# Two transformer layers: gated linear attention, latent attention, cross attention, routed experts

A Trainium2 kernel in raw Bass, and a series of changes to it. Each change is traced through the code, then its result is given.

The kernel runs two layers over 16 tiles of 128 tokens, in four quads of four tiles, with one instruction stream per engine and named semaphores as the only order between streams. Layer 0 uses gated linear attention and layer 1 latent attention; in both, each quad then does cross attention and a router. After its quads, each layer sorts the tokens into 24 slots of 128 rows, and the experts run six turns of four slots. Constants and weights sit in the SBUF tensors cst and wts, each split at `C_LATE` or `W_LATE` into an early load (consts_in, weights_in) and a late load (late_in). The expert weights of layer 0 arrive under w_in at the start, and those of layer 1 are loaded once y_ps shows that the 24 slots of layer 0 are done.

## The inputs

The reference program's inputs, by name, type and shape:

~~~text
x: float32 [8, 256, 128]
ctx_2048: float32 [8, 256, 256]
mask_BxS2_fk1: float32 [8, 256]
mask_BxS2_ik0: int32 [8, 256]
L0_attn_Wq: float32 [128, 64]
L0_attn_Wk: float32 [128, 64]
L0_attn_Wv: float32 [128, 128]
L0_attn_Wg: float32 [128, 128]
L0_attn_Wgk1: float32 [128, 16]
L0_attn_Wgk2: float32 [16, 64]
L0_attn_bgk2: float32 [64]
L0_attn_norm_w: float32 [16]
L0_attn_Wo: float32 [128, 128]
L0_xattn_W_src: float32 [256, 256]
L0_xattn_b_src: float32 [256]
L0_xattn_W_tgt: float32 [128, 128]
L0_xattn_b_tgt: float32 [128]
L0_xattn_W_out: float32 [128, 256]
L0_xattn_b_out: float32 [128]
L0_ffn_router_w: float32 [128, 8]
L0_ffn_router_b: float32 [8]
L0_ffn_w1: float32 [8, 128, 1024]
L0_ffn_w2: float32 [8, 512, 128]
L1_attn_W_DQ: float32 [128, 32]
L1_attn_W_UQ: float32 [32, 128]
L1_attn_W_QR: float32 [32, 64]
L1_attn_W_DKV: float32 [128, 32]
L1_attn_W_UK: float32 [32, 128]
L1_attn_W_UV: float32 [32, 128]
L1_attn_W_KR: float32 [128, 4]
L1_attn_W_O: float32 [128, 128]
L1_xattn_b: float32 [1]
L1_ffn_w_gate: float32 [128, 8]
L1_ffn_b_gate: float32 [8]
L1_ffn_W1: float32 [8, 128, 512]
L1_ffn_b1: float32 [8, 512]
L1_ffn_W2: float32 [8, 512, 128]
L1_ffn_b2: float32 [8, 128]
~~~

## The kernel

This version passes the check below. Parts that the changes do not touch are left out, as marked.

~~~python
import numpy as np
import concourse.bass as bass
from concourse import mybir
from contextlib import ExitStack
FP32 = mybir.dt.float32
BF16 = mybir.dt.bfloat16
I32 = mybir.dt.int32
U32 = mybir.dt.uint32
ALU = mybir.AluOpType
ACT = mybir.ActivationFunctionType
AX = mybir.AxisListType
B, T, D, DC = 8, 256, 128, 256
P = 128
TILES = B * T // P
QT = 4
QN = QT * P
QUADS = TILES // QT
QB = QN // T
CHUNK = 64
GH, DK, DV = 8, 8, 16
XH, XD = 8, 16
STRIP = 32
XG = XH // 4
Q_PARTS = (0, 0, 0, None, 1, 1, 2)
K_PARTS = (0, 1, 2, None, 0, 1, 0)
SLOT_ROWS = len(Q_PARTS) * XD
ROW_BIAS = 3 * XD
ROW_MAX = ROW_BIAS + 1
MH, MD, MR, ML = 16, 8, 4, 32
MG = MH // 4
EXP, F = 8, 512
SLOTS = 24
EPS = 1e-5
LN_EXP, SILU = "natural_log_exp_and_others", "silu_and_others"
BIG = 1e30
CLIP = 80.0
X_COLS, M_COLS = D + XH, D + MH
CONST_PLAN = [("ident", 128), ("chunk_mask", 128), ("tri", 128), ("ones", 128), ("head_mask", 8),
              ("block_mask", 128), ("reset", 512), ("x_sel", XG * X_COLS), ("iota8", 8),
              ("iota8m", 8), ("slot_iota", SLOTS), ("scan_reset", 128), ("neg_half", 32), ("eps", 32),
              ("tile_starts", TILES), ("q_one", 1), ("k_ones", 1),
              ("clip_mask", 128), ("lat_rope", 256), ("q_rope", 256), ("m_sel", MG * M_COLS), ("sel_rope", MG * 128)]
WEIGHT_PLAN = [("wq", 128), ("wk", 128), ("wv", 128), ("wg", 128), ("wgk1", 128), ("wgk2", 128), ("bgk", 1),
               ("norm_w", 16), ("wo", 128), ("x_q", 128), ("x_k", 2 * 128), ("x_v", 2 * 128),
               ("x_qb", 1), ("x_kb", 1), ("x_vb", 128), ("x_out", 2 * 128), ("x_ob", 128),
               ("r0_w", EXP), ("r0_b", EXP), ("m_lat", 128), ("m_qr", 128), ("m_q", MG * 128),
               ("m_k", MG * 128), ("m_v", 128), ("m_o", 128), ("x1_b", 1), ("r1_w", EXP), ("r1_b", EXP),
               ("b1", EXP * 4), ("b2", EXP * D)]
def columns(plan):
    at, out = 0, {}
    for name, n in plan:
        out[name] = (at, n)
        at += n
    return out, at
CC, CN = columns(CONST_PLAN)
WC, WN = columns(WEIGHT_PLAN)
C_LATE, W_LATE = CC["clip_mask"][0], WC["m_lat"][0]
def build(nc, A):
    ctx = ExitStack()
    with ctx:
        def sb(name, shape, dt=FP32):
            return ctx.enter_context(nc.sbuf_tensor(name, shape, dt))
        sems = {}
        def S(name):
            if name not in sems:
                sems[name] = ctx.enter_context(nc.semaphore(name))
            return sems[name]
        cst = sb("cst", [P, CN])
        wts = sb("wts", [P, WN])
        def C(name, rows=P, r0=0):
            a, n = CC[name]
            return cst[r0:r0 + rows, a:a + n]
        def W(name, rows=P, r0=0):
            a, n = WC[name]
            return wts[r0:r0 + rows, a:a + n]
        x_all = sb("x_all", [P, TILES, D])
        xn_all = sb("xn_all", [P, TILES, D])
        xq = sb("xq", [P, QT, D])
        xn = sb("xn", [P, QT, D])
        xnT = sb("xnT", [P, QN])
        unused = sb("unused", [P, 1])
        stats = sb("stats", [P, QT, 6])
# ... lines 83 to 96 left out
        rs = sb("rs", [P, QT * GH])
        oT = sb("oT", [P, QN])
        ctxT = sb("ctxT", [P, 2, QN])
        mask_row = sb("mask_row", [P, B * T])
# ... lines 101 to 162 left out
        ps = ctx.enter_context(nc.psum_tensor("ps", [P, 8, 512], FP32))
        def bank(b, rows=P, r0=0):
            return ps[r0:r0 + rows, b, :]
        ident = C("ident")
        block = ctx.enter_context(nc.Block())
        def tri3(ap, k):
            return ap.rearrange("p (a b) -> p a b", a=k)
        def dve_wait(v, sem, value):
            v.wait_ge(sem, value)
            v.memset(unused[0:1, 0:1], 0.0)
# ... lines 173 to 189 left out
        def pe_ln(pe, n, b):
            for j in range(QT):
                pe.wait_ge(S("ln_xn"), n * QT + j + 1)
                i = pe.transpose(bank(b)[:, j * P:(j + 1) * P], xn[:, j, :], ident)
            i.then_inc(S("ln_xnT_ps"), 1)
        def act_ln(a, n, b):
            a.wait_ge(S("ln_xnT_ps"), n + 1)
            a.activation(xnT[:, :], bank(b), ACT.Copy).then_inc(S("ln_xnT"), 1)
# ... lines 198 to 275 left out
        def chunks(ap, odd):
            return ap.rearrange("p (j c t) -> p j c t", c=2, t=CHUNK)[:, :, odd, :]
# ... lines 278 to 314 left out
        def dve_gla(v, n):
# ... lines 316 to 320 left out
            v.wait_ge(S("gk"), n + 1)
            v.tensor_tensor_scan(cum, C("reset"), negz, 0.0, ALU.mult, ALU.add).then_inc(S("cum"), 1)
            v.wait_ge(S("eb"), n + 1)
            v.wait_ge(S("q_ps"), n + 1)
# ... lines 325 to 386 left out
        def pool_gla(g, n):
            g.wait_ge(S("qe"), n + 1)
            for j in range(QT):
                if j >= 2:
                    g.wait_ge(S("sc_ps"), n * QT + j - 1)
                g.tensor_tensor(qe_bd[:, j % 2, :, :],
                                qe[:, j, :].unsqueeze(1).broadcast_to([P, GH, CHUNK]),
                                C("head_mask").unsqueeze(2).broadcast_to([P, GH, CHUNK]), ALU.mult)\
                 .then_inc(S("qe_bd"), 1)
            g.wait_ge(S("silu"), n + 1)
            g4 = gate[:, :, :].rearrange("p a (h d) -> p (a h) d", d=DV)
            g.tensor_tensor(g4, g4, W("norm_w").unsqueeze(1).broadcast_to([P, QT * GH, DV]), ALU.mult)\
             .then_inc(S("gw"), 1)
            for b in range(QB):
# ... lines 401 to 405 left out
        UB = XH // 2
        UX = QB * UB
        def unit(e):
            return e // UB, 2 * (e % UB)
        ORDER = [("M", 0), ("M", 1), ("M", 2), ("M", 3), ("N", 0), ("M", 4), ("M", 5), ("E", 0), ("M", 6),
                 ("E", 1), ("M", 7), ("E", 2), ("N", 1), ("E", 3), ("E", 4), ("E", 5), ("E", 6), ("E", 7)]
        SCORES = [k for k in ORDER if k[0] != "N"]
        def pair(kind, e):
            return 2 * (SCORES.index((kind, e)) % 3)
        PACK_BANKS = {"k": (2, 4, 6, 7, 2, 4, 6, 7), "q": (6, 7, 4, 5, 6, 7, 6, 7)}
        def pe_project(pe, n):
            pe.wait_ge(S("ctx_in"), 16 * (n + 1))
            for half in range(2):
                i = pe.matmul(bank(3), W("x_k")[:, half * P:(half + 1) * P], ctxT[:, half, :],
                              start=(half == 0), stop=(half == 1))
            i.then_inc(S("xk_ps"), 1)
            for j in range(QT):
                o = bank(5)[:, j * P:(j + 1) * P]
                for half in range(2):
                    pe.matmul(o, ctxT[:, half, j * P:(j + 1) * P], W("x_v")[:, half * P:(half + 1) * P],
                              start=(half == 0), stop=False)
                i = pe.matmul(o, C("ones"), W("x_vb"), start=False, stop=True)
            i.then_inc(S("xv_ps"), 1)
        def pe_pack(pe, side, n, h):
            banks = PACK_BANKS[side]
            if h == 0:
                pe.wait_ge(S(side + "_part2"), n + 1)
            if banks[h] in banks[:h]:
                last = max(k for k in range(h) if banks[k] == banks[h])
                pe.wait_ge(S(side + "_slots"), XH * n + last + 1)
            if side == "q":
                for part, (lo, rows) in enumerate(((0, 64), (64, 32), (96, 16))):
                    i = pe.matmul(bank(banks[h], rows, lo), sel_qp[:, h, lo:lo + rows], q_parts[:, part, :],
                                  start=True, stop=True)
            else:
                for part in range(3):
                    i = pe.matmul(bank(banks[h]), sel_kp[:, part, h, :], k_parts[:, part, :],
                                  start=(part == 0), stop=(part == 2))
            i.then_inc(S(side + "_slots_ps"), 1)
        def pe_keys(pe, n):
            for h in range(XH):
                pe_pack(pe, "k", n, h)
        def pe_xattn(pe, n, layer):
# ... lines 449 to 505 left out
            def to_tokens(b):
                pe.wait_ge(S("xo"), QB * n + b + 1)
                for t in range(2):
                    for g in range(XG):
                        i = pe.matmul(bank(2 + b)[:, t * X_COLS:(t + 1) * X_COLS],
                                      on[b][:, g * T + t * P:g * T + (t + 1) * P],
                                      C("x_sel")[:, g * X_COLS:(g + 1) * X_COLS], start=(g == 0), stop=(g == XG - 1))
                i.then_inc(S("x_tokens"), 1)
            for h in range(4):
# ... lines 515 to 530 left out
            if layer == 0:
                for b in range(QB):
                    pe.wait_ge(S("xon"), QB * n + b + 1)
                    for t in range(2):
                        i = pe.transpose(bank(4 + b)[:, t * P:(t + 1) * P], gate[:, 2 * b + t, :], ident)
                    i.then_inc(S("xoT_ps"), 1)
                for b in range(QB):
                    pe.wait_ge(S("xoT"), QB * n + b + 1)
                    for t in range(2):
                        o, j = bank(b)[:, t * P:(t + 1) * P], 2 * b + t
                        pe.matmul(o, xnT[:, j * P:(j + 1) * P], W("x_out")[:, 0:P], start=True, stop=False)
                        pe.matmul(o, oT[:, j * P:(j + 1) * P], W("x_out")[:, P:2 * P], start=False, stop=False)
                        i = pe.matmul(o, C("ones"), W("x_ob"), start=False, stop=True)
                    i.then_inc(S("xout_ps"), 1)
        def act_parts(a, side, n, src, scale, ready, count):
            parts = q_parts if side == "q" else k_parts
            a.wait_ge(S(ready), count)
            a.activation(parts[:, 0, :], src, ACT.Copy, scale=scale).then_inc(S(side + "_part0"), 1)
            a.wait_ge(S(side + "_rest"), n + 1)
            a.activation(parts[:, 1, :], rest[side], ACT.Copy).then_inc(S(side + "_part1"), 1)
        def dve_rest(v, side, n, src, scale):
            parts = q_parts if side == "q" else k_parts
            v.wait_ge(S(side + "_part0"), n + 1)
            v.scalar_tensor_tensor(rest[side], src, scale, parts[:, 0, :], ALU.mult, ALU.subtract)\
             .then_inc(S(side + "_rest"), 1)
# ... lines 556 to 561 left out
        def act_slots(a, side, n, layer):
            out, ones = (qs, "q_one") if side == "q" else (ks[layer], "k_ones")
            for h in range(XH):
                a.wait_ge(S(side + "_slots_ps"), XH * n + h + 1)
                a.activation(out[0:SLOT_ROWS, h, :], bank(PACK_BANKS[side][h], SLOT_ROWS), ACT.Identity,
                             bias=C(ones, SLOT_ROWS)).then_inc(S(side + "_slots"), 1)
        def act_key_part(a, part, n, q, layer):
            if part == 1:
                a.wait_ge(S("k_rest"), n + 1)
                a.activation(k_parts[:, 1, :], rest["k"], ACT.Copy).then_inc(S("k_part1"), 1)
                return
            if layer == 0:
                a.wait_ge(S("kf"), n + 1)
            else:
                a.wait_ge(S("k_in"), 16 * (q + 1))
            a.activation(k_parts[:, 0, :], kf if layer == 0 else ctxT[:, 0, :], ACT.Copy)\
             .then_inc(S("k_part0"), 1)
        def dve_keys(v, n, q):
            v.wait_ge(S("xk_ps"), n + 1)
            v.scalar_tensor_tensor(kf, bank(3), W("x_kb"), mask_row[:, bass.ds(q * QN, QN)], ALU.add, ALU.mult)\
             .then_inc(S("kf"), 1)
        def dve_values(v, n, q):
# ... lines 584 to 587 left out
        def pool_key_parts(g, n, q):
            g.wait_ge(S("k_part0"), n + 1)
            g.tensor_tensor(rest["k"], ctxT[:, 0, :], k_parts[:, 0, :], ALU.subtract).then_inc(S("k_rest"), 1)
            g.wait_ge(S("k_rest"), n + 1)
            g.wait_ge(S("k_part1"), n + 1)
            g.tensor_tensor(k_parts[:, 2, :], rest["k"], k_parts[:, 1, :], ALU.subtract)\
             .then_inc(S("k_part2"), 1)
        def act_xattn(a, n, q, layer):
            MX = QB * MH // 2
# ... lines 597 to 629 left out
        def dve_xattn(v, n, q, layer):
# ... lines 631 to 642 left out
            STEPS = 4 + layer
# ... lines 644 to 669 left out
            for b in range(QB):
                t = slice(2 * b, 2 * b + 2)
                v.wait_ge(S("x_tokens"), QB * n + b + 1)
                o = bank(2 + b)[:, 0:2 * X_COLS].rearrange("p (t c) -> p t c", t=2)
                v.reciprocal(rden[:, t, 0:XH], o[:, :, D:X_COLS]).then_inc(S("xden"), 1)
                v.wait_ge(S("xden"), QB * n + b + 1)
                v.tensor_tensor(gate[:, t, :].rearrange("p t (h d) -> p t h d", h=XH),
                                o[:, :, 0:D].rearrange("p t (h d) -> p t h d", h=XH),
                                rden[:, t, 0:XH].unsqueeze(3).broadcast_to([P, 2, XH, XD]), ALU.mult)\
                 .then_inc(S("xon"), 1)
            for b in range(QB):
                xb = xq[:, 2 * b:2 * b + 2, :]
                if layer == 0:
                    v.wait_ge(S("xout_ps"), QB * n + b + 1)
                    v.tensor_tensor(xb, xb, bank(b)[:, 0:T].rearrange("p (a d) -> p a d", a=2), ALU.add)\
                     .then_inc(S("x2"), 1)
                else:
                    v.wait_ge(S("xon"), QB * n + b + 1)
                    v.tensor_tensor(xb, xb, gate[:, 2 * b:2 * b + 2, :], ALU.add).then_inc(S("x2"), 1)
            v.wait_ge(S("x2"), QB * (n + 1))
        def sp_xattn(sp, n, q, layer):
            sp.wait_ge(S("k_slots"), XH * (n + 1))
            sp.dma_start(ks[layer][ROW_BIAS:ROW_BIAS + 1, :, :],
                         mask_bias[:, bass.ds(q * QN, QN)].unsqueeze(1).broadcast_to([1, XH, QN]))\
              .then_inc(S("mask_row_in"), 16)
            for b in range(QB):
                sp.wait_ge(S("nm_rows"), QB * n + b + 1)
                for part in range(3):
                    sp.dma_start(qs[ROW_MAX + part:ROW_MAX + part + 1, :, b * T:(b + 1) * T],
                                 nm_rows[part * XH:(part + 1) * XH, b * T:(b + 1) * T]).then_inc(S("max_in"), 16)
        MU = MH // 2
        MX = QB * MU
        p_part = [pT[:, c // 2, c % 2 * 512:(c % 2 + 1) * 512] for c in range(4)]
        m_on = [xo0, xo1] + [pT[:, 0, c * 512:(c + 1) * 512] for c in range(2)]
        M_RING = 4
        key_ring = w2[:, 0:M_RING * 2 * T].rearrange("p (u j t) -> p u j t", u=M_RING, j=2)
        def m_head(u, jj):
            hp = u % MU
            return u // MU, hp // 2, STRIP * (2 * (hp % 2) + jj)
        def m_pair(u):
            return 2 * (u % 2)
        def m_bank(b, g):
            return 4 + 2 * b + g // 2
        def pe_mla(pe, n):
            pe.wait_ge(S("ln_xnT"), 3 * (n + QUADS) + 1)
            pe.matmul(bank(1), W("m_lat"), xnT[:, :], start=True, stop=True).then_inc(S("lat_ps"), 1)
            pe.wait_ge(S("lat"), n + 1)
            pe.matmul(bank(2), W("m_qr"), lat[:, :], start=True, stop=True).then_inc(S("qr_ps"), 1)
            kb, qb = (3, 4, 6, 7), (0, 1, 2, 3)
            for g in range(MG):
                pe.matmul(bank(kb[g]), W("m_k")[:, g * P:(g + 1) * P], lat[:, :], start=True, stop=True)\
                  .then_inc(S("mk_ps"), 1)
            for j in range(QT):
                i = pe.matmul(bank(5)[:, j * P:(j + 1) * P], lat[:, j * P:(j + 1) * P], W("m_v"),
                              start=True, stop=True)
            i.then_inc(S("mv_ps"), 1)
            pe.wait_ge(S("tq"), n + 1)
            for g in range(MG):
                if g == MG - 1:
                    pe.wait_ge(S("mka"), MG * n + 1)
                pe.matmul(bank(qb[g]), W("m_q")[:, g * P:(g + 1) * P], lat[:, :], start=True, stop=False)
                pe.matmul(bank(qb[g]), C("sel_rope")[:, g * P:(g + 1) * P], tq[:, :], start=False, stop=True)\
                  .then_inc(S("mq_ps"), 1)
            def scores(u):
                b, hp = u // MU, u % MU
                if u == 0:
                    pe.wait_ge(S("mqa"), MG * (n + 1))
                    pe.wait_ge(S("mka"), MG * (n + 1))
                    pe.wait_ge(S("mva"), n + 1)
                if u >= 2:
# ... lines 740 to 749 left out
            def values(u):
                b, hp = u // MU, u % MU
                pe.wait_ge(S("mp"), MX * n + u + 1)
                for jj in range(2):
                    r, g = STRIP * (2 * (hp % 2) + jj), hp // 2
                    o = bank(m_bank(b, g), STRIP, r)[:, g % 2 * T:(g % 2 + 1) * T]
                    p = pT[:, u % 3, jj * 512:jj * 512 + 3 * P]
                    pe.matmul(o, vm[:, 2 * b, 2 * hp + jj, :], p[:, 0:T], start=True, stop=False,
                              skip_group_check=True)
                    i = pe.matmul(o[:, P:T], vm[:, 2 * b + 1, 2 * hp + jj, :], p[:, T:T + P], start=False,
# ... lines 760 to 788 left out
        def act_mla(a, n):
            kb = (3, 4, 6, 7)
            for g in range(MG):
                a.wait_ge(S("mk_ps"), MG * n + g + 1)
                a.activation(ka[:, g, :], bank(kb[g]), ACT.Copy).then_inc(S("mka"), 1)
            a.wait_ge(S("mv_ps"), n + 1)
# ... lines 795 to 800 left out
            def ring(u):
# ... lines 802 to 807 left out
                i.then_inc(S("key_ring"), 1)
            a.wait_ge(S("mka"), MG * (n + 1))
            for u in range(3):
                ring(u)
# ... lines 812 to 825 left out
        def dve_mla(v, n):
            v.wait_ge(S("lat_ps"), n + 1)
            def rope(name):
                return C(name).unsqueeze(1).broadcast_to([P, QB, T])
            v.tensor_tensor(tri3(lat[:, :], QB), tri3(bank(1), QB), rope("lat_rope"), ALU.mult)\
             .then_inc(S("lat"), 1)
            v.wait_ge(S("qr_ps"), n + 1)
            v.tensor_tensor(tri3(tq[:, :], QB), tri3(bank(2), QB), rope("q_rope"), ALU.mult)\
             .then_inc(S("tq"), 1)
            for g in range(MG):
                v.wait_ge(S("mq_ps"), MG * n + g + 1)
                v.tensor_copy(qa[:, g, :], bank((0, 1, 2, 3)[g])).then_inc(S("mqa"), 1)
            for u in range(MX):
# ... lines 839 to 848 left out
            for b in range(QB):
                t = slice(2 * b, 2 * b + 2)
                v.wait_ge(S("m_tokens"), QB * n + b + 1)
                o = ps[:, 2 * b:2 * b + 2, :]
                v.reciprocal(rden[:, t, :], o[:, :, D:M_COLS]).then_inc(S("mden"), 1)
                v.wait_ge(S("mden"), QB * n + b + 1)
                v.tensor_tensor(gate[:, t, :].rearrange("p t (h d) -> p t h d", h=MH),
# ... lines 856 to 864 left out
        def pe_router(pe, n, layer):
            pe.wait_ge(S("ln_xnT"), 3 * n + 3)
            for j in range(QT):
                i = pe.matmul(bank(1)[:, j * EXP:(j + 1) * EXP], xnT[:, j * P:(j + 1) * P],
                              W("r%d_w" % layer), start=True, stop=True)
            i.then_inc(S("lg_ps"), 1)
# ... lines 871 to 881 left out
        def pe_sort(pe, layer):
            pe.wait_ge(S("onehot"), layer + 1)
            oh = onehot[:, :, :].rearrange("p t e -> p (t e)")
            pe.matmul(bank(0)[:, 0:P], C("tri"), oh, start=True, stop=True)
            pe.matmul(bank(1)[:, 0:P], C("ones"), oh, start=True, stop=True).then_inc(S("rank_ps"), 1)
        def act_sort(a, layer):
            a.wait_ge(S("lless"), layer + 1)
            a.activation(lex[:, :, :], lg[:, :, :], ACT.Exp).then_inc(S("lex"), 1)
        SORT_STEPS = 20
        def dve_sort(v, layer):
# ... lines 892 to 896 left out
            def over(ap, shape, axis):
                return ap.unsqueeze(axis).broadcast_to(shape)
# ... lines 899 to 944 left out
            v.scalar_tensor_tensor(turn_e[:, :], pairs[:, 0:SLOTS // 2:2], float(EXP * EXP),
                                   pairs[:, 1:SLOTS // 2:2], ALU.mult, ALU.add).then_inc(S("slots"), 1)
        PER_TURN = 4
        TURNS = SLOTS // PER_TURN
        def pool_scatter(g, layer):
            g.wait_ge(S("pos"), layer + 1)
            g.wait_ge(S("xn_saved"), QUADS * (layer + 1))
            g.wait_ge(S("zeroed"), 16)
            for t in range(TILES):
                g.indirect_dma_start(A["sorted_x"], bass.IndirectOffsetOnAxis(ap=pos[:, t:t + 1], axis=0),
# ... lines 955 to 962 left out
        def lane(s):
            return 4 * (s % 2)
        def xsT_bank(s):
            return lane(s) + (3 if s < 2 else 0)
        def rows_of(name, slot, count):
            return A[name][bass.ds(slot * P, count * P), :].rearrange("(s p) d -> p s d", p=P)
        def sp_experts(sp, layer):
            sp.wait_ge(S("scattered"), 16 * TILES * (layer + 1))
            sp.dma_start(xs[:, :, :], rows_of("sorted_x", 0, PER_TURN)).then_inc(S("xs_in"), 16)
            def turn(i, last):
                n = i + layer * TURNS
                if not last:
                    sp.wait_ge(S("xsT_ps"), PER_TURN * (n + 1))
                    sp.dma_start(xs[:, :, :], rows_of("sorted_x", (i + 1) * PER_TURN, PER_TURN))\
                      .then_inc(S("xs_in"), 16)
                for p in range(2):
                    sp.wait_ge(S("ys"), PER_TURN * n + 2 * p + 4)
                    sp.dma_start(rows_of("sorted_y", i * PER_TURN + 2 * p, 2), ys[:, 2 * p:2 * p + 2, :])\
                      .then_inc(S("y_out%d" % p), 16)
            with sp.Fori(0, TURNS - 1) as i:
                turn(i, False)
            turn(TURNS - 1, True)
# ... lines 985 to 988 left out
        def pe_experts(pe, layer):
            pe.wait_ge(S("slots"), layer + 1)
            pe.wait_ge(S("w_in"), 32 * (layer + 1))
            wsrc = w2 if layer == 0 else w2b
            with pe.Fori(0, TURNS) as i:
                n = i + layer * TURNS
                def rows_in(s):
                    if s >= 2:
                        pe.wait_ge(S("ys"), PER_TURN * n + s - 1)
                    pe.transpose(bank(xsT_bank(s))[:, 0:P], xs[:, s, :], ident).then_inc(S("xsT_ps"), 1)
                def hidden(s):
                    pe.wait_ge(S("xsT"), PER_TURN * n + s + 1)
                    if layer == 0:
                        for half in range(2):
                            k = pe.matmul(bank(lane(s) + 1 + half), xsT[:, s, :],
                                          w1[:, bass.ds(es[s] * (2 * F) + half * F, F)], start=True, stop=True)
                    else:
                        k = pe.matmul(bank(lane(s) + 1), xsT[:, s, :], w1b[:, bass.ds(es[s] * F, F)],
                                      start=True, stop=True)
                    k.then_inc(S("h_ps"), 1)
                def turned(s):
                    pe.wait_ge(S("hid"), PER_TURN * n + s + 1)
                    for j in range(4):
                        k = pe.transpose(bank(lane(s) + 3)[:, j * P:(j + 1) * P], hid[:, s % 2, j * P:(j + 1) * P],
                                         ident)
                    k.then_inc(S("hT_ps"), 1)
                def rows_out(s):
                    pe.wait_ge(S("hidT"), PER_TURN * n + s + 1)
                    if s >= 2:
                        pe.wait_ge(S("ys"), PER_TURN * n + s + 1)
                    for j in range(4):
                        k = pe.matmul(bank(lane(s))[:, 0:D], hidT[:, s % 2, j * P:(j + 1) * P],
                                      wsrc[:, bass.ds(es[s] * (4 * D) + j * D, D)], start=(j == 0), stop=(j == 3))
                    k.then_inc(S("y_ps"), 1)
                pe.wait_ge(S("xs_in"), 16 * (n + 1))
                rows_in(0)
                rows_in(1)
                es = slot_experts(pe, i)
                hidden(0)
                hidden(1)
                rows_in(2)
                rows_in(3)
                turned(0)
                turned(1)
                hidden(2)
                hidden(3)
                rows_out(0)
                rows_out(1)
                turned(2)
                turned(3)
                rows_out(2)
                rows_out(3)
        def act_experts(a, layer):
            a.wait_ge(S("slots"), layer + 1)
            with a.Fori(0, TURNS) as i:
                n = i + layer * TURNS
                if layer == 1:
                    es = slot_experts(a, i)
                def rows_in(s):
                    a.wait_ge(S("xsT_ps"), PER_TURN * n + s + 1)
                    a.activation(xsT[:, s, :], bank(xsT_bank(s))[:, 0:P], ACT.Copy).then_inc(S("xsT"), 1)
                def hidden(s):
                    a.wait_ge(S("h_ps"), PER_TURN * n + s + 1)
                    if layer == 0:
                        a.activation(act_a[:, s % 2, :], bank(lane(s) + 1), ACT.Silu).then_inc(S("silu_a"), 1)
                    else:
                        a.activation(hid[:, s % 2, :], bank(lane(s) + 1), ACT.Copy).then_inc(S("hid"), 1)
                def turned(s):
                    a.wait_ge(S("hT_ps"), PER_TURN * n + s + 1)
                    if layer == 0:
                        a.activation(hidT[:, s % 2, :], bank(lane(s) + 3), ACT.Copy).then_inc(S("hidT"), 1)
                    else:
                        for j in range(4):
                            k = a.activation(hidT[:, s % 2, j * P:(j + 1) * P],
                                             bank(lane(s) + 3)[:, j * P:(j + 1) * P],
                                             ACT.Relu, bias=W("b1")[:, bass.ds(es[s] * 4 + j, 1)])
                        k.then_inc(S("hidT"), 1)
                for pair_of, more in ((0, True), (2, False)):
                    if pair_of == 0:
                        rows_in(0)
                        rows_in(1)
                    hidden(pair_of)
                    hidden(pair_of + 1)
                    if more:
                        rows_in(2)
                        rows_in(3)
                    turned(pair_of)
                    turned(pair_of + 1)
        def dve_experts(v, layer):
            v.wait_ge(S("slots"), layer + 1)
            with v.Fori(0, TURNS) as i:
                n = i + layer * TURNS
                if layer == 1:
                    es = slot_experts(v, i)
                if layer == 0:
                    for s in range(PER_TURN):
                        v.wait_ge(S("silu_a"), PER_TURN * n + s + 1)
                        v.tensor_tensor(hid[:, s % 2, :], bank(lane(s) + 2), act_a[:, s % 2, :], ALU.mult)\
                         .then_inc(S("hid"), 1)
                for s in range(PER_TURN):
                    v.wait_ge(S("y_ps"), PER_TURN * n + s + 1)
                    v.wait_ge(S("y_out%d" % (s // 2)), 16 * (n + 1))
                    if layer == 0:
                        v.tensor_copy(ys[:, s, :], bank(lane(s))[:, 0:D]).then_inc(S("ys"), 1)
                    else:
                        v.tensor_tensor(ys[:, s, :], bank(lane(s))[:, 0:D], W("b2")[:, bass.ds(es[s] * D, D)],
                                        ALU.add).then_inc(S("ys"), 1)
        def dve_combine(v, q, layer, first=False):
            tiles = bass.ds(q * QT, QT)
            y = xn_all[:, tiles, :]
            p = prob[:, tiles].unsqueeze(2).broadcast_to([P, QT, D])
            if first:
                v.wait_ge(S("gathered_first"), 16 * QT * (layer + 1))
            else:
                v.wait_ge(S("gathered"), 16 * (TILES - QT) * (layer + 1))
            if layer == 0:
                v.wait_ge(S("x_saved"), QUADS + q)
            v.tensor_tensor(y, y, p, ALU.mult).then_inc(S("yp"), 1)
            v.wait_ge(S("yp"), q + layer * QUADS + 1)
            out = xq[:, :, :] if layer == 0 else x_all[:, tiles, :]
            v.tensor_tensor(out, y, x_all[:, tiles, :], ALU.add).then_inc(S("x_next"), 1)
            if layer == 0:
                v.wait_ge(S("x_next"), q + 1)
        def sp_context(sp, q):
            sp.wait_ge(S("k_part2"), QUADS + q)
            sp.wait_ge(S("xva"), QUADS + q)
            sp.dma_start(ctxT[:, 0, :], A["ctxT"][:, 0, bass.ds(q * QN, QN)]).then_inc(S("k_in"), 16)
            sp.dma_start(ctxT[:, 1, :].rearrange("p (a d) -> p a d", a=QT),
                         A["ctxv"][:, bass.ds(q * QT, QT), :]).then_inc(S("v_in"), 16)
        @block.sync
        def _(sp):
            sp.dma_start(xq[:, :, :], A["x"][:, 0:QT, :]).then_inc(S("x_in"), 16)
            sp.dma_start(cst[:, 0:C_LATE], A["consts"][:, 0:C_LATE]).then_inc(S("consts_in"), 16)
            sp.dma_start(wts[:, 0:W_LATE], A["weights"][:, 0:W_LATE]).then_inc(S("weights_in"), 16)
            sp.dma_start(ctxT[:, :, :], A["ctxT"][:, :, 0:QN]).then_inc(S("ctx_in"), 16)
            sp.dma_start(mask_row[:, :], A["mask"].broadcast_to([P, B * T])).then_inc(S("mask_in"), 16)
            sp.dma_start(mask_col[:, :], A["mask_col"]).then_inc(S("mask_in"), 16)
            sp.dma_start(x_all[:, QT:, :], A["x"][:, QT:, :]).then_inc(S("x_in"), 16)
            with sp.Fori(0, QUADS - 1) as q:
                sp.wait_ge(S("xv_ps"), q + 1)
                sp.dma_start(ctxT[:, :, :], A["ctxT"][:, :, bass.ds((q + 1) * QN, QN)]).then_inc(S("ctx_in"), 16)
                sp_xattn(sp, q, q, 0)
            sp_xattn(sp, QUADS - 1, QUADS - 1, 0)
            sp_context(sp, 0)
            sp.wait_ge(S("x_saved"), QUADS)
            sp.dma_start(mask_i[:, :],
                         A["mask_i"].broadcast_to([P, B * T])).then_inc(S("mask_in"), 16)
            sp_experts(sp, 0)
            with sp.Fori(0, QUADS - 1) as q:
                sp_xattn(sp, q + QUADS, q, 1)
                sp_context(sp, q + 1)
            sp_xattn(sp, 2 * QUADS - 1, QUADS - 1, 1)
            sp_experts(sp, 1)
            with sp.Fori(0, QUADS) as q:
                sp.wait_ge(S("x_next"), QUADS + q + 1)
                sp.dma_start(A["out"][:, bass.ds(q * QT, QT), :], x_all[:, bass.ds(q * QT, QT), :]).then_inc(S("out_written"), 16)
            sp.wait_ge(S("out_written"), 16 * QUADS)
        @block.gpsimd
        def _(g):
            g.memset(zeros[:, :], 0.0).then_inc(S("zeros"), 1)
            g.memset(am[:, :, :, :], 0.0).then_inc(S("cleared"), 1)
            g.memset(ke_bd[:, :, :], 0.0).then_inc(S("cleared"), 1)
            g.memset(sel_kp[:, :, :, :], 0.0).then_inc(S("cleared"), 1)
            g.memset(sel_qp[:, :, :], 0.0).then_inc(S("cleared"), 1)
            g.memset(vm[:, :, :, :], 1.0).then_inc(S("filled"), 1)
            g.wait_ge(S("consts_in"), 16)
            g.wait_ge(S("weights_in"), 16)
            with g.Fori(0, QUADS) as q:
                pool_ln(g, 3 * q)
                pool_gla(g, q)
                pool_ln(g, 3 * q + 1)
                pool_ln(g, 3 * q + 2)
            g.wait_ge(S("x2"), QB * QUADS)
            pool_key_parts(g, QUADS, 0)
            pool_scatter(g, 0)
            g.wait_ge(S("y_ps"), SLOTS)
            g.memset(w2[:, 0:8 * T], 0.0).then_inc(S("ring_clear"), 1)
            pool_gather(g, 0)
            def quad(q, last):
                n = q + QUADS
                for k in range(3):
                    pool_ln(g, 3 * n + k)
                if not last:
                    g.wait_ge(S("x2"), QB * (n + 1))
                    pool_key_parts(g, n + 1, q + 1)
            with g.Fori(0, QUADS - 1) as q:
                quad(q, False)
            quad(QUADS - 1, True)
            pool_scatter(g, 1)
            pool_gather(g, 1)
        @block.scalar
        def _(a):
            a.wait_ge(S("consts_in"), 16)
            a.wait_ge(S("weights_in"), 16)
            a.wait_ge(S("cleared"), 2)
            a.dma_start(w1[:, :], A["w1_0"]).then_inc(S("w_in"), 16)
            a.dma_start(w2[:, :], A["w2_0"]).then_inc(S("w_in"), 16)
            a.wait_ge(S("zeros"), 1)
            a.dma_start(A["sorted_x"].rearrange("(s p) d -> p s d", p=P),
                        zeros[:, :].unsqueeze(1).broadcast_to([P, SLOTS, D])).then_inc(S("zeroed"), 16)
            a.dma_start(cst[:, C_LATE:], A["consts"][:, C_LATE:]).then_inc(S("late_in"), 16)
            a.dma_start(wts[:, W_LATE:], A["weights"][:, W_LATE:]).then_inc(S("late_in"), 16)
            a.preload_act_table_set(LN_EXP)
            def quad(q, layer, last):
                n = q + layer * QUADS
                act_slots(a, "k", n, layer)
                act_ln(a, 3 * n, 0)
                act_gla(a, q) if layer == 0 else act_mla(a, q)
                act_ln(a, 3 * n + 1, 0)
                act_xattn(a, n, q, layer)
                if not last:
                    act_key_part(a, 0, n + 1, q + 1, layer)
                act_ln(a, 3 * n + 2, 0)
                if not last:
                    act_key_part(a, 1, n + 1, q + 1, layer)
                act_router(a, n, q)
            for part in range(2):
                act_key_part(a, part, 0, 0, 0)
            for layer in range(2):
                with a.Fori(0, QUADS - 1) as q:
                    quad(q, layer, False)
                quad(QUADS - 1, layer, True)
                if layer == 0:
                    for part in range(2):
                        act_key_part(a, part, QUADS, 0, 1)
                act_sort(a, layer)
                if layer == 0:
                    a.preload_act_table_set(SILU)
                act_experts(a, layer)
                if layer == 0:
                    a.preload_act_table_set(LN_EXP)
                    a.wait_ge(S("y_ps"), SLOTS)
                    a.dma_start(w1b, A["w1_1"]).then_inc(S("w_in"), 16)
                    a.dma_start(w2b, A["w2_1"]).then_inc(S("w_in"), 16)
                    a.wait_ge(S("late_in"), 32)
                if layer == 0:
                    a.wait_ge(S("ring_clear"), 1)
        @block.tensor
        def _(pe):
            pe.wait_ge(S("consts_in"), 16)
            pe.wait_ge(S("weights_in"), 16)
            pe.wait_ge(S("selections"), 8)
            def quad(q, layer, last):
                n = q + layer * QUADS
                pe_keys(pe, n)
                pe_ln(pe, 3 * n, 0)
                pe_gla(pe, q) if layer == 0 else pe_mla(pe, q)
                pe_ln(pe, 3 * n + 1, 0)
                pe_xattn(pe, n, layer)
                if layer == 0 and not last:
                    pe_project(pe, n + 1)
                pe_ln(pe, 3 * n + 2, 0)
                pe_router(pe, n, layer)
            pe_project(pe, 0)
            for layer in range(2):
                with pe.Fori(0, QUADS - 1) as q:
                    quad(q, layer, False)
                quad(QUADS - 1, layer, True)
                pe_sort(pe, layer)
                pe_experts(pe, layer)
                if layer == 0:
                    pe.wait_ge(S("ys"), SLOTS + 2)
                    pe.wait_ge(S("late_in"), 32)
        @block.vector
        def _(v):
            v.wait_ge(S("filled"), 1)
            v.wait_ge(S("consts_in"), 16)
            v.wait_ge(S("weights_in"), 16)
            v.wait_ge(S("cleared"), 4)
            v.tensor_copy(ident_b[:, :], ident).then_inc(S("selections"), 1)
            dims = ident.rearrange("p (h d) -> p h d", h=XH)
            for slot, (qp, kp) in enumerate(zip(Q_PARTS, K_PARTS)):
                if qp is not None:
                    at = slice(slot * XD, (slot + 1) * XD)
                    v.tensor_copy(sel_qp[:, :, at], dims)
# ... lines 1264 to 1272 left out
            def quad(q, last):
                dve_ln(v, 3 * q)
                dve_values(v, q, q)
                dve_gla(v, q)
                dve_ln(v, 3 * q + 1)
                dve_xattn(v, q, q, 0)
                dve_ln(v, 3 * q + 2)
                if not last:
                    dve_keys(v, q + 1, q + 1)
                    dve_rest(v, "k", q + 1, kf, 1.0)
                dve_router(v, q, q, 0)
                if not last:
                    v.wait_ge(S("x_saved"), q + 1)
                    v.tensor_copy(xq[:, :, :], x_all[:, bass.ds((q + 1) * QT, QT), :]).then_inc(S("x_out"), 1)
                    dve_last_part(v, "k", q + 1)
                    v.wait_ge(S("x_out"), q + 1)
            with v.Fori(0, QUADS - 1) as q:
                quad(q, False)
            quad(QUADS - 1, True)
            dve_sort(v, 0)
            v.wait_ge(S("mask_in"), 48)
            v.tensor_copy(mask_row[:, :], mask_i[:, :]).then_inc(S("mask1"), 1)
            v.wait_ge(S("mask1"), 1)
            m3 = mask_row[:, :].rearrange("p (b t) -> p b t", b=B)
            v.tensor_reduce(has[:, :], m3, AX.X, ALU.max).then_inc(S("mask1"), 1)
            v.wait_ge(S("mask1"), 2)
            v.tensor_scalar(nothas[:, :], has[:, :], -1.0, 1.0, ALU.mult, ALU.add).then_inc(S("mask1"), 1)
            v.wait_ge(S("mask1"), 3)
            v.tensor_tensor(m3[0:1], m3[0:1], nothas[0:1, :].unsqueeze(2).broadcast_to([1, B, T]), ALU.max)\
             .then_inc(S("mask1"), 1)
            v.wait_ge(S("mask1"), 4)
            v.tensor_scalar(mask_bias[:, :], mask_row[0:1, :], 1.0, BIG, ALU.subtract, ALU.mult)\
             .then_inc(S("mask1"), 1)
            dve_experts(v, 0)
            v.wait_ge(S("late_in"), 32)
            dve_combine(v, 0, 0, True)
            def quad1(q, last):
                n = q + QUADS
                dve_ln(v, 3 * n)
                dve_mla(v, q)
                dve_ln(v, 3 * n + 1)
                dve_xattn(v, n, q, 1)
                dve_ln(v, 3 * n + 2)
                dve_router(v, n, q, 1)
                if not last:
                    dve_combine(v, q + 1, 0)
            with v.Fori(0, QUADS - 1) as q:
                quad1(q, False)
            quad1(QUADS - 1, True)
            dve_sort(v, 1)
# ... lines 1323 to 1326 left out
def constants():
    c = np.zeros((P, CN), np.float32)
    def put(name, a, r0=0):
        at, n = CC[name]
        a = np.asarray(a, np.float32)
        c[r0:r0 + a.shape[0], at:at + n] = a.reshape(a.shape[0], n)
# ... lines 1333 to 1335 left out
    put("tri", p[:, None] < p[None])
    put("ones", np.ones((P, P)))
    k = p % 64
    put("head_mask", k[:, None] // DK == np.arange(GH)[None])
    put("block_mask", k[:, None] // DK == (p // DV)[None])
    put("reset", np.broadcast_to(np.arange(QN) % CHUNK != 0, (P, QN)))
    lim = np.where(p[:, None] <= p[None], CLIP, -BIG)
    put("clip_mask", lim)
    inv = (np.float32(10000.0) ** (-np.arange(0, MR, 2, dtype=np.float32) / MR)).astype(np.float32)
    ang = np.arange(T, dtype=np.float32)[None] * inv[:, None]
# ... lines 1346 to 1352 left out
    put("q_rope", np.concatenate([np.tile(cos4, (MH, 1)), np.tile(sin4, (MH, 1))]))
# ... lines 1354 to 1379 left out
def weights(I):
    w = np.zeros((P, WN), np.float32)
    def put(name, a):
        at, n = WC[name]
        w[0:a.shape[0], at:at + n] = a.reshape(a.shape[0], n)
# ... lines 1385 to 1389 left out
    put("wq", np.tile(I["L0_attn_Wq"], (1, 2)))
    put("wk", np.tile(I["L0_attn_Wk"], (1, 2)))
# ... lines 1392 to 1394 left out
    put("wgk2", np.tile(I["L0_attn_Wgk2"], (1, 2)))
    put("bgk", np.tile(I["L0_attn_bgk2"], 2)[:, None])
# ... lines 1397 to 1433 left out
def kernel(**inputs):
# ... lines 1435 to 1438 left out
    I = {k: np.asarray(v) for k, v in inputs.items()}
# ... lines 1440 to 1457 left out
    for name, a in arrays.items():
        a = np.ascontiguousarray(a)
        feed["in_" + name] = a
        A[name] = nc.dram_tensor("in_" + name, a.shape, mybir.dt.from_np(a.dtype), kind="ExternalInput").ap()
    for name in ("sorted_x", "sorted_y"):
        A[name] = nc.dram_tensor(name, (SLOTS * P, D), mybir.dt.float32, kind="Internal").ap()
    A["out"] = nc.dram_tensor("out_x", (P, TILES, D), mybir.dt.float32, kind="ExternalOutput").ap()
# ... lines 1465 to 1469 left out
~~~

## The check

Each version is built for the chip and then run in the instruction-level simulator with its race detector on. The run must end, and the outputs must be finite and agree with the reference within bounds. A version can fail by a data race (a PSUM bank conflict among them), a semaphore race, a deadlock, NaN or inf, wrong values, a read of memory that it has not written, or a refusal by the build. The simulator fills memory that was never written with NaN and refuses most reads of bytes that still belong to an earlier tile.

## Change 1, to the kernel above

~~~diff
--- before.py
+++ after.py
@@ -36,10 +36,10 @@
 CLIP = 80.0
 X_COLS, M_COLS = D + XH, D + MH
 CONST_PLAN = [("ident", 128), ("chunk_mask", 128), ("tri", 128), ("ones", 128), ("head_mask", 8),
-              ("block_mask", 128), ("reset", 512), ("x_sel", XG * X_COLS), ("iota8", 8),
+              ("block_mask", 128), ("reset", 512), ("clip_mask", 128), ("lat_rope", 256),
+              ("q_rope", 256), ("x_sel", XG * X_COLS), ("m_sel", MG * M_COLS), ("sel_rope", MG * 128), ("iota8", 8),
               ("iota8m", 8), ("slot_iota", SLOTS), ("scan_reset", 128), ("neg_half", 32), ("eps", 32),
-              ("tile_starts", TILES), ("q_one", 1), ("k_ones", 1),
-              ("clip_mask", 128), ("lat_rope", 256), ("q_rope", 256), ("m_sel", MG * M_COLS), ("sel_rope", MG * 128)]
+              ("tile_starts", TILES), ("q_one", 1), ("k_ones", 1)]
 WEIGHT_PLAN = [("wq", 128), ("wk", 128), ("wv", 128), ("wg", 128), ("wgk1", 128), ("wgk2", 128), ("bgk", 1),
                ("norm_w", 16), ("wo", 128), ("x_q", 128), ("x_k", 2 * 128), ("x_v", 2 * 128),
                ("x_qb", 1), ("x_kb", 1), ("x_vb", 128), ("x_out", 2 * 128), ("x_ob", 128),
~~~

The change moves clip_mask, lat_rope, q_rope, m_sel and sel_rope up into the middle of CONST_PLAN, ahead of or between the constants from x_sel to k_ones. Two things are to be checked: whether every constant that layer 0 reads after only a consts_in wait lies below C_LATE, and whether every reader of a column at or above C_LATE is ordered after late_in reaches 32.

`C_LATE` is `CC["clip_mask"][0]`, and the diff leaves that line alone. The constants from ident to reset take 128 + 128 + 128 + 128 + 8 + 128 + 512 = 1160 columns. clip_mask now follows reset, so `C_LATE` falls from 1682 to 1160, while x_sel starts at 1800 and k_ones stands at 3409. The load behind consts_in, `cst[:, 0:C_LATE]`, no longer writes any constant from x_sel to k_ones.

Those columns arrive only with `cst[:, C_LATE:]`, issued on the scalar queue behind the loads of w1 and w2 and the clearing of sorted_x. All three waits for late_in at 32 stand after the experts of layer 0. In the first quad, act_slots reads `bias=C(ones, SLOT_ROWS)` with k_ones after its wait on k_slots_ps, and to_tokens reads x_sel after its wait on xo; no wait on late_in stands before either.

Issuing the load earlier on the scalar queue orders nothing: the Trainium skill's page "DMA: Bandwidth & Descriptors" says that only the full semaphore count means the data has landed. Layer 0 therefore reads bytes of cst that are still unwritten.

Verdict: it reads memory that it has not written, or goes out of bounds.

Result: the version read memory that it had not written, or went out of bounds.

~~~text
RuntimeError: Attempt to read data for sbuf tensor cst (id: 6) accessed memory that's uninitialized
~~~

## Change 2, to the kernel above

~~~diff
--- before.py
+++ after.py
@@ -36,10 +36,10 @@
 CLIP = 80.0
 X_COLS, M_COLS = D + XH, D + MH
 CONST_PLAN = [("ident", 128), ("chunk_mask", 128), ("tri", 128), ("ones", 128), ("head_mask", 8),
-              ("block_mask", 128), ("reset", 512), ("x_sel", XG * X_COLS), ("iota8", 8),
+              ("block_mask", 128), ("reset", 512), ("clip_mask", 128), ("lat_rope", 256),
+              ("q_rope", 256), ("x_sel", XG * X_COLS), ("m_sel", MG * M_COLS), ("sel_rope", MG * 128), ("iota8", 8),
               ("iota8m", 8), ("slot_iota", SLOTS), ("scan_reset", 128), ("neg_half", 32), ("eps", 32),
-              ("tile_starts", TILES), ("q_one", 1), ("k_ones", 1),
-              ("clip_mask", 128), ("lat_rope", 256), ("q_rope", 256), ("m_sel", MG * M_COLS), ("sel_rope", MG * 128)]
+              ("tile_starts", TILES), ("q_one", 1), ("k_ones", 1)]
 WEIGHT_PLAN = [("wq", 128), ("wk", 128), ("wv", 128), ("wg", 128), ("wgk1", 128), ("wgk2", 128), ("bgk", 1),
                ("norm_w", 16), ("wo", 128), ("x_q", 128), ("x_k", 2 * 128), ("x_v", 2 * 128),
                ("x_qb", 1), ("x_kb", 1), ("x_vb", 128), ("x_out", 2 * 128), ("x_ob", 128),
@@ -54,7 +54,6 @@
     return out, at
 CC, CN = columns(CONST_PLAN)
 WC, WN = columns(WEIGHT_PLAN)
-C_LATE, W_LATE = CC["clip_mask"][0], WC["m_lat"][0]
 def build(nc, A):
     ctx = ExitStack()
     with ctx:
@@ -1117,12 +1116,17 @@
                          A["ctxv"][:, bass.ds(q * QT, QT), :]).then_inc(S("v_in"), 16)
         @block.sync
         def _(sp):
+            sp.dma_start(cst[:, :], A["consts"]).then_inc(S("consts_in"), 16)
+            sp.dma_start(wts[:, :], A["weights"]).then_inc(S("weights_in"), 16)
             sp.dma_start(xq[:, :, :], A["x"][:, 0:QT, :]).then_inc(S("x_in"), 16)
-            sp.dma_start(cst[:, 0:C_LATE], A["consts"][:, 0:C_LATE]).then_inc(S("consts_in"), 16)
-            sp.dma_start(wts[:, 0:W_LATE], A["weights"][:, 0:W_LATE]).then_inc(S("weights_in"), 16)
-            sp.dma_start(ctxT[:, :, :], A["ctxT"][:, :, 0:QN]).then_inc(S("ctx_in"), 16)
             sp.dma_start(mask_row[:, :], A["mask"].broadcast_to([P, B * T])).then_inc(S("mask_in"), 16)
             sp.dma_start(mask_col[:, :], A["mask_col"]).then_inc(S("mask_in"), 16)
+            sp.dma_start(ctxT[:, :, :], A["ctxT"][:, :, 0:QN]).then_inc(S("ctx_in"), 16)
+            sp.wait_ge(S("zeros"), 1)
+            sp.dma_start(A["sorted_x"].rearrange("(s p) d -> p s d", p=P),
+                         zeros[:, :].unsqueeze(1).broadcast_to([P, SLOTS, D])).then_inc(S("zeroed"), 16)
+            sp.dma_start(w1[:, :], A["w1_0"]).then_inc(S("w_in"), 16)
+            sp.dma_start(w2[:, :], A["w2_0"]).then_inc(S("w_in"), 16)
             sp.dma_start(x_all[:, QT:, :], A["x"][:, QT:, :]).then_inc(S("x_in"), 16)
             with sp.Fori(0, QUADS - 1) as q:
                 sp.wait_ge(S("xv_ps"), q + 1)
@@ -1134,6 +1138,9 @@
             sp.dma_start(mask_i[:, :],
                          A["mask_i"].broadcast_to([P, B * T])).then_inc(S("mask_in"), 16)
             sp_experts(sp, 0)
+            sp.wait_ge(S("y_ps"), SLOTS)
+            sp.dma_start(w1b, A["w1_1"]).then_inc(S("w_in"), 16)
+            sp.dma_start(w2b, A["w2_1"]).then_inc(S("w_in"), 16)
             with sp.Fori(0, QUADS - 1) as q:
                 sp_xattn(sp, q + QUADS, q, 1)
                 sp_context(sp, q + 1)
@@ -1181,13 +1188,6 @@
             a.wait_ge(S("consts_in"), 16)
             a.wait_ge(S("weights_in"), 16)
             a.wait_ge(S("cleared"), 2)
-            a.dma_start(w1[:, :], A["w1_0"]).then_inc(S("w_in"), 16)
-            a.dma_start(w2[:, :], A["w2_0"]).then_inc(S("w_in"), 16)
-            a.wait_ge(S("zeros"), 1)
-            a.dma_start(A["sorted_x"].rearrange("(s p) d -> p s d", p=P),
-                        zeros[:, :].unsqueeze(1).broadcast_to([P, SLOTS, D])).then_inc(S("zeroed"), 16)
-            a.dma_start(cst[:, C_LATE:], A["consts"][:, C_LATE:]).then_inc(S("late_in"), 16)
-            a.dma_start(wts[:, W_LATE:], A["weights"][:, W_LATE:]).then_inc(S("late_in"), 16)
             a.preload_act_table_set(LN_EXP)
             def quad(q, layer, last):
                 n = q + layer * QUADS
@@ -1217,10 +1217,6 @@
                 act_experts(a, layer)
                 if layer == 0:
                     a.preload_act_table_set(LN_EXP)
-                    a.wait_ge(S("y_ps"), SLOTS)
-                    a.dma_start(w1b, A["w1_1"]).then_inc(S("w_in"), 16)
-                    a.dma_start(w2b, A["w2_1"]).then_inc(S("w_in"), 16)
-                    a.wait_ge(S("late_in"), 32)
                 if layer == 0:
                     a.wait_ge(S("ring_clear"), 1)
         @block.tensor
@@ -1248,7 +1244,6 @@
                 pe_experts(pe, layer)
                 if layer == 0:
                     pe.wait_ge(S("ys"), SLOTS + 2)
-                    pe.wait_ge(S("late_in"), 32)
         @block.vector
         def _(v):
             v.wait_ge(S("filled"), 1)
@@ -1304,7 +1299,6 @@
             v.tensor_scalar(mask_bias[:, :], mask_row[0:1, :], 1.0, BIG, ALU.subtract, ALU.mult)\
              .then_inc(S("mask1"), 1)
             dve_experts(v, 0)
-            v.wait_ge(S("late_in"), 32)
             dve_combine(v, 0, 0, True)
             def quad1(q, last):
                 n = q + QUADS
~~~

The change loads cst and wts whole, drops the late_in loads and waits, reorders CONST_PLAN, and issues the expert-weight and sorted_x-clearing DMAs from the sync queue. Two things are to be checked: whether every read of a formerly late column is ordered after consts_in or weights_in, and whether each sync load into w1, w2, w1b and w2b follows the last access to the bytes it overwrites.

`sp.dma_start(cst[:, :], A["consts"])` raises consts_in by 16 and the whole wts load raises weights_in by 16. The gpsimd, scalar, tensor and vector streams each wait for both at 16 before they read a constant or a weight, and the Trainium skill's page "DMA: Bandwidth & Descriptors" takes the full 16 as all data landed. Readers and `put` find columns by name through CC, so the new order of CONST_PLAN moves both alike. Every formerly late column is covered.

The w1 and w2 loads bring w_in to 32, and pe_experts starts layer 0 behind `pe.wait_ge(S("w_in"), 32 * (layer + 1))`. The sync queue issues the w1b and w2b loads after `sp.wait_ge(S("y_ps"), SLOTS)`. Six turns of four rows_out give exactly 24. The last increment sits on the final layer 0 matmul, and the skill's page "TensorE: Matmul & The Clock Gate" says that matmuls complete in program order. So all expert reads of w1 and w2 in layer 0 are over, and the first two loads have landed. The gpsimd memset of the key ring in w2 has no order against the w1b and w2b loads in the kernel above either, and that kernel passes, so they share no bytes. Layer 1 reads w1b and w2b only at w_in 64, which takes all four loads.

Verdict: it passes the check.

Result: the version passed the check.

## Change 3, on top of change 2

~~~diff
--- before.py
+++ after.py
@@ -1188,7 +1188,6 @@
             a.wait_ge(S("consts_in"), 16)
             a.wait_ge(S("weights_in"), 16)
             a.wait_ge(S("cleared"), 2)
-            a.preload_act_table_set(LN_EXP)
             def quad(q, layer, last):
                 n = q + layer * QUADS
                 act_slots(a, "k", n, layer)
@@ -1212,11 +1211,7 @@
                     for part in range(2):
                         act_key_part(a, part, QUADS, 0, 1)
                 act_sort(a, layer)
-                if layer == 0:
-                    a.preload_act_table_set(SILU)
                 act_experts(a, layer)
-                if layer == 0:
-                    a.preload_act_table_set(LN_EXP)
                 if layer == 0:
                     a.wait_ge(S("ring_clear"), 1)
         @block.tensor
@@ -1232,6 +1227,7 @@
                 pe_ln(pe, 3 * n + 1, 0)
                 pe_xattn(pe, n, layer)
                 if layer == 0 and not last:
+                    pe.wait_ge(S("x2"), QB * (n + 1))
                     pe_project(pe, n + 1)
                 pe_ln(pe, 3 * n + 2, 0)
                 pe_router(pe, n, layer)
~~~

The change removes three preload_act_table_set calls and makes the tensor queue wait on x2 before each pe_project inside the layer 0 quads. Two things are to be checked: whether x2 can reach QB * (n + 1) without anything that pe_project(pe, n + 1) or later tensor work produces, and whether every activation still runs with a table set that holds its function.

QB is 512 // 256 = 2. On the tensor queue, pe_xattn for n comes before the new wait and raises xout_ps once for each b. dve_xattn raises x2 once for each b after `v.wait_ge(S("xout_ps"), QB * n + b + 1)`, which gives 2(n + 1) in all. The consumers of pe_project(pe, n + 1) come afterwards on their queues: dve_keys, which waits for xk_ps at n + 2, follows dve_xattn, dve_values, which waits for xv_ps at n + 2, stands in the next quad, and act_key_part, which waits for kf at n + 2, follows act_xattn. On sync, trip q waits for xv_ps at q + 1, which pe_project(pe, q) gave, before its sp_xattn. The new wait is met by work that stands before every use of that projection, and no circle forms.

The removed calls carry no then_inc, so no count changes. The printed functions include Copy, Identity, Exp, Silu and Relu. The Trainium skill's page "ScalarE: Activation LUTs" states that a pass of the compiler back end puts a table load before every activation that needs one. Exp and Silu therefore still meet their own tables; what can change is when the loads run and how many there are.

Verdict: it passes the check.

Result: the version passed the check.

## Change 4, to the kernel above

~~~diff
--- before.py
+++ after.py
@@ -1304,7 +1304,6 @@
             v.tensor_scalar(mask_bias[:, :], mask_row[0:1, :], 1.0, BIG, ALU.subtract, ALU.mult)\
              .then_inc(S("mask1"), 1)
             dve_experts(v, 0)
-            v.wait_ge(S("late_in"), 32)
             dve_combine(v, 0, 0, True)
             def quad1(q, last):
                 n = q + QUADS
~~~

The change removes the vector queue's late_in wait between dve_experts(v, 0) and the first dve_combine. Two things are to be checked: whether every vector read of late cst or wts columns, lat_rope in dve_mla first, is ordered behind late_in through lat_ps or another semaphore, and whether the vector work ahead of that point, dve_combine and dve_ln, reads only columns below C_LATE and W_LATE.

dve_mla begins with `v.wait_ge(S("lat_ps"), n + 1)`, and its reads of lat_rope and q_rope come after that line. lat_ps is raised by the m_lat matmul in pe_mla. The tensor queue reaches that matmul only past its own `pe.wait_ge(S("late_in"), 32)`, which follows pe_experts for layer 0. The two late loads add 16 each, so 32 means that both cst and wts are complete. The first lat_ps increment therefore carries that order to vector, and later vector reads, such as `W("b2")` in dve_experts for layer 1, stand behind the same wait on the same queue.

Between the removed line and that wait stand dve_combine and `dve_ln(v, 3 * n)`. dve_combine works on xn_all, prob, x_all and xq, and names no column of cst or wts. dve_ln takes the stream and an index, and the same function runs twelve times in layer 0, before vector has any wait on late_in, in a kernel that passes the check. Its columns are thus early ones. No vector read lost its order.

Verdict: it passes the check.

Result: the version passed the check.

## Change 5, to the kernel above

~~~diff
--- before.py
+++ after.py
@@ -1248,7 +1248,6 @@
                 pe_experts(pe, layer)
                 if layer == 0:
                     pe.wait_ge(S("ys"), SLOTS + 2)
-                    pe.wait_ge(S("late_in"), 32)
         @block.vector
         def _(v):
             v.wait_ge(S("filled"), 1)
~~~

The change removes the tensor queue's late_in wait between pe_experts for layer 0 and the layer 1 quads. Two things are to be checked: whether the m_lat read in pe_mla follows an ln_xnT increment that the scalar queue makes only after its own late_in wait, and whether the layer 1 tensor work before that, pe_keys and pe_ln, reads no column at or above C_LATE or W_LATE.

pe_mla opens with `pe.wait_ge(S("ln_xnT"), 3 * (n + QUADS) + 1)` and then reads `W("m_lat")`. With QUADS = 4 and n = 0 the count is 13. act_ln on the scalar queue raises ln_xnT by one per call, three calls per quad, so the four quads of layer 0 give 12. The thirteenth comes from `act_ln(a, 3 * n, 0)` in the first layer 1 quad, and the scalar queue passes `a.wait_ge(S("late_in"), 32)` before that quad. Both late loads, 16 each, have landed by then. The m_lat read is ordered, and the tensor reads of m_qr, m_k, m_v, m_q and sel_rope stand after it on the same queue.

Two pieces of layer 1 tensor work come earlier. pe_keys calls pe_pack on side "k", whose matmuls read `sel_kp[:, part, h, :]` and `k_parts[:, part, :]`, neither in cst nor in wts. pe_ln transposes xn with ident, which fills columns 0 to 127 of cst, far below `C_LATE` at 1682. Neither touches a late column, so the removed wait ordered nothing that lacks another order.

Verdict: it passes the check.

Result: the version passed the check.
